# A change to a kernel

A Trainium2 kernel in raw Bass. Each change is traced through the code before it is run; then its result is given, and at the end why.

## The inputs

From the reference program:

~~~python
kernel_name = 'mk_xattn_seq_d1_seqx_r2_3674f1'
~~~

The reference program's inputs, by name, type and shape:

~~~text
x: float32 [16, 256, 2048]
ctx_4096: float32 [16, 256, 2048]
mask_Bx1x4096_ff1: float32 [16, 1, 2048]
L0_xattn_W_in: float32 [768, 256]
L0_xattn_b_in: float32 [768]
L0_xattn_W_out: float32 [256, 256]
L0_xattn_b_out: float32 [256]
~~~

## The kernel

This version passes the check below.

~~~python
from contextlib import ExitStack
import concourse.bass as bass
from concourse import mybir
F32 = mybir.dt.float32
F32R = mybir.dt.float32r
F16 = mybir.dt.float16
BF16 = mybir.dt.bfloat16
ALU = mybir.AluOpType
ACT = mybir.ActivationFunctionType
AX = mybir.AxisListType
P = 128
N, C, T = 16, 256, 2048
HEADS, CHUNK = 8, 64
DH = C // HEADS
G = C // P
UNIT = 512
STEP = 128
UB = T // UNIT
SB = T // STEP
SU = UNIT // STEP
CU = UNIT // CHUNK
UNITS, STEPS = N * UB, N * SB
HI, LO = 0, 1
EPS = 1e-5
NEG = -1e9
SCALE = 1.0 / DH ** 0.5
NEG_PARTS = (-998244352.0, -1753088.0, -2560.0)
FIRST = -12
LOOP_AT = 26
LOOPS = N - 3
LAST = STEPS + 15
class At:
    def __init__(self, b, i):
        self.b, self.i = b, i
        self.fixed = isinstance(b, int)
    def item(self, lag, period, per_batch, total):
        i = self.i - lag
        if i % period:
            return None
        n = i // period
        if self.fixed:
            return n if 0 <= self.b * per_batch + n < total else None
        assert 0 <= n and (LOOPS - 1) * per_batch + n < total
        return n
    def count(self, per_batch, n):
        return self.b * per_batch + n
def wait(eng, at, sem, per_batch, n, times=1):
    value = at.b * (per_batch * times) + n * times
    if at.fixed and value <= 0:
        return
    assert at.fixed or n > 0
    eng.wait_ge(sem, value)
def wait_all(eng, at, waits, registers):
    values = [(sem, at.b * (per_batch * times) + n * times) for sem, per_batch, n, times in waits]
    if at.fixed:
        values = [(sem, value) for sem, value in values if value > 0]
    else:
        assert all(n > 0 for _, _, n, _ in waits)
        for (sem, value), register in zip(values, registers):
            eng.reg_mov(register, value)
        values = [(sem, register) for (sem, _), register in zip(values, registers)]
    for sem, value in values:
        eng.wait_ge(sem, value)
def all_steps(eng, step):
    for i in range(FIRST, LOOP_AT):
        step(At(0, i))
    with eng.Fori(0, LOOPS) as b:
        for i in range(LOOP_AT, LOOP_AT + SB):
            step(At(b, i))
    for i in range(LOOP_AT, LAST - LOOPS * SB):
        step(At(LOOPS, i))
def build(nc, x, ctx_in, masks, w_in, b_in, w_out, b_out, out):
    es = ExitStack()
    with es:
        def sb(name, shape, dt):
            return es.enter_context(nc.sbuf_tensor(name, shape, dt))
        def sem(name):
            return es.enter_context(nc.semaphore(name))
        es.enter_context(nc.allow_non_contiguous_dma(reason="bias vectors, once"))
        w_rows = sb("w_rows", [P, 3 * G, C], F32)
        wo_rows = sb("wo_rows", [P, G, C], F32)
        w_t = sb("w_t", [P, 4 * G * G, P], F32)
        w_hi = sb("w_hi", [P, 4 * G * G, P], F32R)
        w_lo = sb("w_lo", [P, 4 * G * G, P], F32R)
        b_in_col = sb("b_in_col", [P, 3 * G], F32)
        b_out_col = sb("b_out_col", [P, G], F32)
        q_bias = sb("q_bias", [P, G], F32)
        y_bias = sb("y_bias", [P, G], F32)
        ident = sb("ident", [P, P], F32)
        neg_w = sb("neg_w", [P, P], BF16)
        minus_half, minus_one, eps = (sb(name, [P, G], F32) for name in ("minus_half", "minus_one", "eps"))
        ctx_raw = [sb(f"ctx_raw{i}", [P, G, UNIT], F32) for i in range(2)]
        ctx_hi = [sb(f"ctx_hi{i}", [P, G, UNIT], F32R) for i in range(2)]
        ctx_lo = [sb(f"ctx_lo{i}", [P, G, UNIT], F32R) for i in range(2)]
        x_sb = [sb(f"x_sb{i}", [P, G, UNIT], F32) for i in range(2)]
        mask = [sb(f"mask{i}", [P, UNIT], F32) for i in range(4)]
        masked = [sb(f"masked{i}", [P, UNIT], BF16) for i in range(2)]
        q_sb = [sb(f"q_sb{i}", [P, 2, G, CU, 2 * CHUNK], F16) for i in range(2)]
        k_whole = [sb(f"k_whole{g}", [P, UNIT], F32) for g in range(G)]
        k_dense = [sb(f"k_dense{g}", [P, 2, UNIT], F16) for g in range(G)]
        k_sb = [sb(f"k_sb{i}", [P, G, 2, 2, UNIT], F16) for i in range(2)]
        v_sb = [sb(f"v_sb{i}", [P, 2, CU, 4 * 2 * CHUNK], F16) for i in range(2)]
        row_max = [sb(f"row_max{i}", [P, 8], F32) for i in range(2)]
        row_sum = [sb(f"row_sum{i}", [P, 8], F32) for i in range(2)]
        row_inv = [sb(f"row_inv{i}", [P, 8], F32) for i in range(4)]
        probs = [sb(f"probs{i}", [P, 4 * P], F32) for i in range(4)]
        pt_hi = [sb(f"pt_hi{i}", [P, 4 * P], F16) for i in range(2)]
        pt_lo = [sb(f"pt_lo{i}", [P, 4 * P], F16) for i in range(2)]
        o_hi = [sb(f"o_hi{i}", [P, G, UNIT], F32R) for i in range(2)]
        o_lo = [sb(f"o_lo{i}", [P, G, UNIT], F32R) for i in range(2)]
        o_whole = [sb(f"o_whole{i}", [P, G, UNIT // 2], F32) for i in range(2)]
        y_sb = [sb(f"y_sb{i}", [P, UNIT], F32) for i in range(2)]
        z_sb = sb("z_sb", [P, UB, G, UNIT], F32)
        stats = sb("stats", [P, G, UB, 6], F32)
        mean_var = sb("mean_var", [P, G, 2], F32)
        var_eps = sb("var_eps", [P, G], F32)
        rstd = sb("rstd", [P, G], F32)
        shift = sb("shift", [P, G], F32)
        out_sb = [sb(f"out_sb{i}", [P, UNIT], F32) for i in range(4)]
        def bank(name):
            return es.enter_context(nc.psum_tensor(name, [P, UNIT], F32))
        qk_bank = bank("qk_bank")
        vy_bank = bank("vy_bank")
        s_bank = [bank(f"s_bank{i}") for i in range(2)]
        t_bank = [bank(f"t_bank{i}") for i in range(2)]
        o_bank = [bank(f"o_bank{i}") for i in range(2)]
        w_loaded, consts_ready, w_turned, w_copied, w_split, w_hi_done = (
            sem("w_loaded"), sem("consts_ready"), sem("w_turned"), sem("w_copied"), sem("w_split"), sem("w_hi_done"))
        q_bias_ready, y_bias_psum, y_bias_ready = sem("q_bias_ready"), sem("y_bias_psum"), sem("y_bias_ready")
        ident_zeroed, neg_zeroed = sem("ident_zeroed"), sem("neg_zeroed")
        q_zeroed, k_zeroed, v_zeroed = sem("q_zeroed"), sem("k_zeroed"), sem("v_zeroed")
        ctx_loaded = [sem(f"ctx_loaded{i}") for i in range(2)]
        x_loaded = [sem(f"x_loaded{i}") for i in range(2)]
        mask_loaded = [sem(f"mask_loaded{i}") for i in range(4)]
        k_spread = [sem(f"k_spread{i}") for i in range(2)]
        out_free = [sem(f"out_free{i}") for i in range(4)]
        ctx_hi_done, ctx_lo_done, masked_done = sem("ctx_hi_done"), sem("ctx_lo_done"), sem("masked_done")
        qk_proj, qk_hi_done = sem("qk_proj"), sem("qk_hi_done")
        k_lo_done, q_lo_done = sem("k_lo_done"), sem("q_lo_done")
        v_proj, v_hi_done, v_lo_done = sem("v_proj"), sem("v_hi_done"), sem("v_lo_done")
        scored, max_done, shifted, exp_done = sem("scored"), sem("max_done"), sem("shifted"), sem("exp_done")
        sum_done, inv_done, normed = sem("sum_done"), sem("inv_done"), sem("normed")
        turned, pt_hi_done, pt_lo_done = sem("turned"), sem("pt_hi_done"), sem("pt_lo_done")
        attended, o_hi_done, o_lo_done = sem("attended"), sem("o_hi_done"), sem("o_lo_done")
        y_proj, y_masked, z_done = sem("y_proj"), sem("y_masked"), sem("z_done")
        aggregated, rstd_chain, rstd_done = sem("aggregated"), sem("rstd_chain"), sem("rstd_done")
        out_done = sem("out_done")
        def w_block(matrix, co, ci):
            return (matrix * G + co) * G + ci
        def scores_of(at, lag=0):
            return at.item(lag, 1, SB, STEPS)
        def qk_of(at, lag=0):
            return at.item(-5 + lag, 1, SB, UNITS * 4)
        def v_of(at, lag=0):
            return at.item(-2 + lag, 2, SB // 2, UNITS * 2)
        def o_of(at):
            return at.item(6, 2, SB // 2, UNITS * 2)
        def y_of(at, lag=0):
            return at.item(9 + lag, 2, SB // 2, UNITS * G)
        def ctx_load_of(at):
            return at.item(-12, 4, UB, UNITS)
        def ctx_split_of(at, ci):
            return at.item(-7 + ci, 4, UB, UNITS)
        def mask_load_of(at):
            return at.item(-3, 4, UB, UNITS)
        def masked_of(at):
            return at.item(-1, 4, UB, UNITS)
        def x_load_of(at):
            return at.item(5, 4, UB, UNITS)
        def rstd_of(at):
            return at.item(25, SB, 1, N)
        def out_of(at, lag=0):
            for v in range(UB):
                n = at.item(26 + lag + v, SB, 1, N)
                if n is not None:
                    return n, v
            return None
        def o_tile(h):
            return o_bank[h % 2][:, :].rearrange("p (g t) -> p g t", g=G)
        def v_moves(v, half, part):
            moves = []
            psum = vy_bank[:, :].rearrange("p (a h s d) -> p a h s d", h=2 * G, s=2, d=DH)
            chunks = v_sb[v % 2][:, part, :, :].rearrange("p (a b) (h w) -> p a b h w", b=2, w=2 * CHUNK)
            for ab in range(2):
                for slot in range(2):
                    dst = chunks[64 * slot:64 * slot + 64, 2 * half:2 * half + 2, ab, :, DH * slot:DH * slot + DH]
                    moves.append((dst, psum[64 * ab:64 * ab + 64, :, :, slot, :]))
            return [(k == 3, m) for k, m in enumerate(moves)]
        block = es.enter_context(nc.Block())
        @block.sync
        def _(sp):
            sp.dma_start(w_rows[:, :, :], w_in.rearrange("(t p) c -> p t c", p=P)).then_inc(w_loaded, 16)
            sp.dma_start(wo_rows[:, :, :], w_out.rearrange("(t p) c -> p t c", p=P)).then_inc(w_loaded, 16)
            sp.dma_start(b_in_col[:, :], b_in.rearrange("(t p) -> p t", p=P)).then_inc(w_loaded, 16)
            sp.dma_start(b_out_col[:, :], b_out.rearrange("(t p) -> p t", p=P)).then_inc(w_loaded, 16)
            ctx_v = ctx_in.rearrange("n (g p) t -> n p g t", p=P)
            x_v = x.rearrange("n (g p) t -> n p g t", p=P)
            out_v = out.rearrange("n (g p) t -> n g p t", p=P)
            def tokens(v):
                t0 = v % UB * UNIT
                return slice(t0, t0 + UNIT)
            registers = [sp.alloc_register(f"wait{k}") for k in range(5)]
            def step(at):
                spread, waits = None, []
                j = qk_of(at, 1)
                if j is not None and j % 4 < G:
                    spread = v, g = j // 4, j % 4
                    if at.fixed and at.b == 0 and v < 2 and g == 0:
                        sp.wait_ge(k_zeroed, v + 1)
                    waits += [(k_lo_done, UB * G, v * G + g + 1, 1), (scored, SB, (v - 1) * SU, 1)]
                v_ctx, v_mask, v_x = ctx_load_of(at), mask_load_of(at), x_load_of(at)
                if v_ctx is not None:
                    waits.append((ctx_lo_done, UB * G, (v_ctx - 1) * G, 1))
                if v_mask is not None:
                    waits.append((y_masked, UB * G, (v_mask - 3) * G, 1))
                if v_x is not None:
                    waits.append((z_done, UB * G, (v_x - 1) * G, 1))
                wait_all(sp, at, waits, registers)
                if spread is not None:
                    v, g = spread
                    for quad in range(4):
                        rows = slice(DH * quad, DH * (quad + 1))
                        sp.dma_start(k_sb[v % 2][rows, g, :, quad % 2, :], k_dense[g][rows, :, :]) \
                          .then_inc(k_spread[v % 2], 16)
                if v_ctx is not None:
                    v = v_ctx
                    sp.dma_start(ctx_raw[v % 2][:, :, :], ctx_v[at.b + v // UB, :, :, tokens(v)]) \
                      .then_inc(ctx_loaded[v % 2], 16)
                if v_mask is not None:
                    v = v_mask
                    row = masks[at.b + v // UB, :, tokens(v)]
                    sp.dma_start(mask[v % 4][:, :], row.to_broadcast([P, UNIT])).then_inc(mask_loaded[v % 4], 16)
                if v_x is not None:
                    v = v_x
                    sp.dma_start(x_sb[v % 2][:, :, :], x_v[at.b + v // UB, :, :, tokens(v)]) \
                      .then_inc(x_loaded[v % 2], 16)
                bv = out_of(at, 1)
                if bv is not None:
                    n, v = bv
                    for g in range(G):
                        m = v * G + g
                        wait(sp, at, out_done, UB * G, n * UB * G + m + 1)
                        sp.dma_start(out_v[at.b + n, g, :, tokens(v)], out_sb[m % 4][:, :]) \
                          .then_inc(out_free[m % 4], 16)
            all_steps(sp, step)
            for s in out_free:
                sp.wait_ge(s, 16 * N * UB * G // 4 + 16)
        @block.gpsimd
        def _(pool):
            pool.memset(ident[:, :], 0.0).then_inc(ident_zeroed, 1)
            for tile, value in ((minus_half, -0.5), (minus_one, -1.0), (eps, EPS)):
                pool.memset(tile[:, :], value).then_inc(consts_ready, 1)
            pool.wait_ge(ident_zeroed, 1)
            pool.affine_select(out=ident[:, :], in_=ident[:, :], compare_op=ALU.not_equal, fill=1.0, base=0,
                               pattern=[[-1, P]], channel_multiplier=1).then_inc(consts_ready, 1)
            for i in range(2):
                pool.memset(k_sb[i][:, :, :, :, :].bitcast(F32), 0.0).then_inc(k_zeroed, 1)
            def step(at):
                r = scores_of(at, 2)
                if r is not None:
                    wait(pool, at, inv_done, SB, r + 1)
                    p3 = probs[r % 4][:, :].rearrange("p (a k) -> p a k", k=CHUNK)
                    inv = row_inv[r % 4][:, :].unsqueeze(2).to_broadcast([P, 8, CHUNK])
                    pool.tensor_tensor(p3, p3, inv, ALU.mult).then_inc(normed, 1)
                j = qk_of(at, 1)
                if j is not None and j % 4 < G:
                    v, g = j // 4, j % 4
                    wait(pool, at, qk_hi_done, SB, j + 1)
                    pool.tensor_tensor(k_dense[g][:, LO, :], k_whole[g][:, :], k_dense[g][:, HI, :], ALU.subtract) \
                        .then_inc(k_lo_done, 1)
                h = o_of(at)
                if h is not None:
                    v, cols = h // 2, slice(256 * (h % 2), 256 * (h % 2) + 256)
                    wait(pool, at, o_hi_done, SB // 2, h + 1)
                    pool.tensor_tensor(o_lo[v % 2][:, :, cols], o_whole[h % 2][:, :, :],
                                       o_hi[v % 2][:, :, cols].bitcast(F32), ALU.subtract).then_inc(o_lo_done, 1)
                y = y_of(at, 1)
                if y is not None:
                    v, g = y // G, y % G
                    wait(pool, at, y_masked, UB * G, y + 1)
                    if g == 0:
                        wait(pool, at, x_loaded[v % 2], UB // 2, v // 2 + 1, 16)
                    wait(pool, at, out_done, UB * G, y - UB * G + 1)
                    pool.tensor_tensor(z_sb[:, v % UB, g, :], y_sb[y % 2][:, :], x_sb[v % 2][:, g, :], ALU.add) \
                        .then_inc(z_done, 1)
                for ci in range(G):
                    v = ctx_split_of(at, ci)
                    if v is not None:
                        wait(pool, at, ctx_hi_done, UB, v + 1)
                        pool.tensor_tensor(ctx_lo[v % 2][:, ci, :], ctx_raw[v % 2][:, ci, :],
                                           ctx_hi[v % 2][:, ci, :].bitcast(F32), ALU.subtract).then_inc(ctx_lo_done, 1)
                n = rstd_of(at)
                if n is not None:
                    wait(pool, at, aggregated, 1, n + 1)
                    wait(pool, at, out_done, UB * G, n * UB * G)
                    pool.tensor_tensor(var_eps[:, :], mean_var[:, :, 1], eps[:, :], ALU.add).then_inc(rstd_chain, 1)
                    wait(pool, at, rstd_chain, 1, n + 1)
                    pool.tensor_tensor(rstd[:, :], var_eps[:, :], minus_half[:, :], ALU.pow).then_inc(rstd_done, 1)
                    wait(pool, at, rstd_done, 3, 3 * n + 1)
                    pool.tensor_tensor(shift[:, :], mean_var[:, :, 0], rstd[:, :], ALU.mult).then_inc(rstd_done, 1)
                    wait(pool, at, rstd_done, 3, 3 * n + 2)
                    pool.tensor_tensor(shift[:, :], shift[:, :], minus_one[:, :], ALU.mult).then_inc(rstd_done, 1)
            pool.wait_ge(k_zeroed, 2)
            all_steps(pool, step)
        @block.scalar
        def _(act):
            for s in out_free:
                act.sem_inc(s, 16)
            act.wait_ge(w_loaded, 64)
            nc.scalar.mul(q_bias[:, :], b_in_col[:, 0:G], SCALE).then_inc(q_bias_ready, 1)
            for m in range(4):
                act.wait_ge(w_turned, m + 1)
                src = (s_bank + t_bank)[m]
                nc.scalar.activation(w_t[:, 4 * m:4 * m + 4, :], src[:, :].rearrange("p (a c) -> p a c", c=P), ACT.Copy,
                                     scale=SCALE if m == 0 else 1.0).then_inc(w_copied, 1)
                act.wait_ge(w_copied, m + 1)
                nc.scalar.activation(w_hi[:, 4 * m:4 * m + 4, :], w_t[:, 4 * m:4 * m + 4, :], ACT.Copy) \
                    .then_inc(w_hi_done, 1)
            act.wait_ge(q_bias_ready, 1)
            def step(at):
                w = v_of(at, 1)
                if w is not None:
                    v, half = w // 2, w % 2
                    if at.fixed and at.b == 0 and v < 2 and half == 0:
                        act.wait_ge(v_zeroed, v + 1)
                    wait(act, at, v_proj, SB // 2, w + 1)
                    wait(act, at, attended, SB, 2 * (w - 4) + 2)
                    for last, (dst, src) in v_moves(v, half, HI):
                        ins = nc.scalar.activation(dst, src, ACT.Copy)
                        if last:
                            ins.then_inc(v_hi_done, 1)
                r = scores_of(at, 3)
                if r is not None:
                    wait(act, at, turned, SB, r + 1)
                    wait(act, at, attended, SB, r - 1)
                    nc.scalar.activation(pt_hi[r % 2][:, :], t_bank[r % 2][:, :], ACT.Copy).then_inc(pt_hi_done, 1)
                h = o_of(at)
                if h is not None:
                    v, half = h // 2, h % 2
                    wait(act, at, attended, SB, 2 * h + 2)
                    wait(act, at, y_proj, UB * G, (v - 1) * G)
                    wait(act, at, o_lo_done, SB // 2, h - 1)
                    nc.scalar.activation(o_whole[h % 2][:, :, :], o_tile(h), ACT.Copy)
                    nc.scalar.activation(o_hi[v % 2][:, :, 256 * half:256 * half + 256], o_tile(h), ACT.Copy) \
                        .then_inc(o_hi_done, 1)
                r = scores_of(at, 1)
                if r is not None:
                    wait(act, at, shifted, SB, r + 1)
                    nc.scalar.activation(probs[r % 4][:, :], probs[r % 4][:, :], ACT.Exp).then_inc(exp_done, 1)
                bv = out_of(at)
                if bv is not None:
                    n, v = bv
                    wait(act, at, rstd_done, 3, 3 * n + 3)
                    for g in range(G):
                        m = v * G + g
                        wait(act, at, out_free[m % 4], 2, 2 * n + m // 4 + 1, 16)
                        nc.scalar.activation(out_sb[m % 4][:, :], z_sb[:, v, g, :], ACT.Identity,
                                             bias=shift[:, g:g + 1], scale=rstd[:, g:g + 1]).then_inc(out_done, 1)
                j = qk_of(at)
                if j is not None:
                    v, g = j // 4, j % 2
                    wait(act, at, qk_proj, SB, j + 1)
                    if j % 4 < G:
                        bias = b_in_col[:, G + g:G + g + 1]
                        wait(act, at, k_lo_done, UB * G, (v - 1) * G + g + 1)
                        nc.scalar.activation(k_whole[g][:, :], qk_bank[:, :], ACT.Identity, bias=bias)
                        wait(act, at, k_spread[(v - 1) % 2], UB // 2, (v + 1) // 2, 16 * 4 * G)
                        nc.scalar.activation(k_dense[g][:, HI, :], qk_bank[:, :], ACT.Identity, bias=bias) \
                            .then_inc(qk_hi_done, 1)
                    else:
                        if at.fixed and at.b == 0 and v < 2 and g == 0:
                            act.wait_ge(q_zeroed, v + 1)
                        wait(act, at, scored, SB, (v - 1) * SU)
                        for up in range(2):
                            rows, cols = slice(64 * up, 64 * up + 64), slice(CHUNK * up, CHUNK * up + CHUNK)
                            ins = nc.scalar.activation(
                                q_sb[v % 2][rows, HI, g, :, cols],
                                qk_bank[rows, :].rearrange("p (c t) -> p c t", t=CHUNK), ACT.Identity,
                                bias=q_bias[rows, g:g + 1])
                        ins.then_inc(qk_hi_done, 1)
                v = ctx_split_of(at, 0)
                if v is not None:
                    wait(act, at, ctx_loaded[v % 2], UB // 2, v // 2 + 1, 16)
                    wait(act, at, v_proj, SB // 2, 2 * (v - 1))
                    nc.scalar.activation(ctx_hi[v % 2][:, :, :], ctx_raw[v % 2][:, :, :], ACT.Copy) \
                        .then_inc(ctx_hi_done, 1)
            all_steps(act, step)
        @block.vector
        def _(dve):
            dve.memset(neg_w[:, :], 0.0).then_inc(neg_zeroed, 1)
            dve.wait_ge(neg_zeroed, 1)
            for r, part in enumerate(NEG_PARTS):
                dve.memset(neg_w[32 * r:32 * r + 1, :], part).then_inc(consts_ready, 1)
            for i in range(2):
                dve.memset(q_sb[i][:, :, :, :, :].bitcast(F32), 0.0).then_inc(q_zeroed, 1)
                dve.memset(v_sb[i][:, :, :, :].bitcast(F32), 0.0).then_inc(v_zeroed, 1)
            for m in range(4):
                dve.wait_ge(w_hi_done, m + 1)
                dve.tensor_tensor(w_lo[:, 4 * m:4 * m + 4, :], w_t[:, 4 * m:4 * m + 4, :],
                                  w_hi[:, 4 * m:4 * m + 4, :].bitcast(F32), ALU.subtract).then_inc(w_split, 1)
            dve.wait_ge(y_bias_psum, 1)
            dve.tensor_tensor(y_bias[:, :], o_bank[0][:, 0:G], b_out_col[:, :], ALU.add).then_inc(y_bias_ready, 1)
            dve.wait_ge(y_bias_ready, 1)
            def step(at):
                j = qk_of(at, 1)
                if j is not None and j % 4 >= G:
                    v, g = j // 4, j % 2
                    wait(dve, at, qk_hi_done, SB, j + 1)
                    for up in range(2):
                        rows, cols = slice(64 * up, 64 * up + 64), slice(CHUNK * up, CHUNK * up + CHUNK)
                        ins = dve.scalar_tensor_tensor(
                            out=q_sb[v % 2][rows, LO, g, :, cols],
                            in0=qk_bank[rows, :].rearrange("p (c t) -> p c t", t=CHUNK),
                            scalar=q_bias[rows, g:g + 1], in1=q_sb[v % 2][rows, HI, g, :, cols],
                            op0=ALU.add, op1=ALU.subtract)
                    ins.then_inc(q_lo_done, 1)
                r = scores_of(at, 2)
                if r is not None:
                    p3 = probs[r % 4][:, :].rearrange("p (a k) -> p a k", k=CHUNK)
                    wait(dve, at, exp_done, SB, r + 1)
                    dve.tensor_reduce(row_sum[r % 2][:, :], p3, AX.X, ALU.add).then_inc(sum_done, 1)
                    wait(dve, at, sum_done, SB, r + 1)
                    wait(dve, at, normed, SB, r - 3)
                    dve.reciprocal(row_inv[r % 4][:, :], row_sum[r % 2][:, :]).then_inc(inv_done, 1)
                r = scores_of(at, 1)
                if r is not None:
                    s3 = s_bank[r % 2][:, :].rearrange("p (a k) -> p a k", k=CHUNK)
                    p3 = probs[r % 4][:, :].rearrange("p (a k) -> p a k", k=CHUNK)
                    wait(dve, at, scored, SB, r + 1)
                    dve.tensor_reduce(row_max[r % 2][:, :], s3, AX.X, ALU.max).then_inc(max_done, 1)
                    wait(dve, at, max_done, SB, r + 1)
                    wait(dve, at, turned, SB, r - 3)
                    dve.tensor_tensor(p3, s3, row_max[r % 2][:, :].unsqueeze(2).to_broadcast([P, 8, CHUNK]),
                                      ALU.subtract).then_inc(shifted, 1)
                w = v_of(at, 1)
                if w is not None:
                    v, half = w // 2, w % 2
                    wait(dve, at, v_hi_done, SB // 2, w + 1)
                    for (last, (dst, src)), (_, (hi, _)) in zip(v_moves(v, half, LO), v_moves(v, half, HI)):
                        ins = dve.tensor_tensor(dst, src, hi, ALU.subtract)
                        if last:
                            ins.then_inc(v_lo_done, 1)
                y = y_of(at, 1)
                if y is not None:
                    v, g = y // G, y % G
                    wait(dve, at, y_proj, UB * G, y + 1)
                    if g == 0:
                        wait(dve, at, mask_loaded[v % 4], UB // 4, v // 4 + 1, 16)
                    wait(dve, at, z_done, UB * G, y - 1)
                    dve.scalar_tensor_tensor(out=y_sb[y % 2][:, :], in0=vy_bank[:, :], scalar=y_bias[:, g:g + 1],
                                             in1=mask[v % 4][:, :], op0=ALU.add, op1=ALU.mult).then_inc(y_masked, 1)
                r = scores_of(at, 3)
                if r is not None:
                    wait(dve, at, pt_hi_done, SB, r + 1)
                    dve.tensor_tensor(pt_lo[r % 2][:, :], t_bank[r % 2][:, :], pt_hi[r % 2][:, :], ALU.subtract) \
                       .then_inc(pt_lo_done, 1)
                v = masked_of(at)
                if v is not None:
                    wait(dve, at, mask_loaded[v % 4], UB // 4, v // 4 + 1, 16)
                    wait(dve, at, scored, SB, (v - 1) * SU)
                    dve.tensor_scalar(masked[v % 2][:, :], mask[v % 4][:, :], 0.0, 0.0, ALU.is_gt, ALU.is_equal) \
                       .then_inc(masked_done, 1)
                y = y_of(at, 2)
                if y is not None:
                    v, g = y // G, y % G
                    last = y % (UB * G) == UB * G - 1
                    wait(dve, at, z_done, UB * G, y + 1)
                    if last:
                        wait(dve, at, rstd_done, 3, 3 * (y // (UB * G)))
                    dve.bn_stats(stats[:, g, v % UB, :], z_sb[:, v % UB, g, :])
                    if last:
                        dve.drain()
                        for g in range(G):
                            ins = dve.bn_aggr(mean_var[:, g, :], stats[:, g, :, :])
                        ins.then_inc(aggregated, 1)
            all_steps(dve, step)
        @block.tensor
        def _(pe):
            pe.wait_ge(w_loaded, 64)
            pe.wait_ge(consts_ready, 4 + len(NEG_PARTS))
            for m in range(4):
                rows = w_rows if m < 3 else wo_rows
                for co in range(G):
                    for ci in range(G):
                        k = co * G + ci
                        src = rows[:, m * G + co if m < 3 else co, ci * P:(ci + 1) * P]
                        ins = nc.tensor.transpose((s_bank + t_bank)[m][:, k * P:(k + 1) * P], src, ident[:, :])
                ins.then_inc(w_turned, 1)
            pe.wait_ge(w_copied, 4)
            for co in range(G):
                for ci in range(G):
                    ins = nc.tensor.matmul(o_bank[0][:, co:co + 1], w_t[:, w_block(3, co, ci), :],
                                           b_in_col[:, 2 * G + ci:2 * G + ci + 1], start=ci == 0, stop=ci == G - 1)
            ins.then_inc(y_bias_psum, 1)
            pe.wait_ge(w_split, 4)
            pe.wait_ge(y_bias_ready, 1)
            def project(dst, matrix, co, hi, lo):
                passes = [(w, a) for w, a in ((w_hi, hi), (w_lo, hi), (w_hi, lo))]
                for k, (w, a) in enumerate(passes):
                    for ci in range(G):
                        ins = nc.tensor.matmul(dst, w[:, w_block(matrix, co, ci), :], a[:, ci, :],
                                               start=k == 0 and ci == 0, stop=k == 2 and ci == G - 1)
                return ins
            def step(at):
                r = scores_of(at, 3)
                if r is not None:
                    wait(pe, at, normed, SB, r + 1)
                    wait(pe, at, pt_lo_done, SB, r - 1)
                    for k in range(4):
                        ins = nc.tensor.transpose(t_bank[r % 2][:, k * P:(k + 1) * P],
                                                  probs[r % 4][:, k * P:(k + 1) * P], ident[:, :])
                    ins.then_inc(turned, 1)
                r = scores_of(at)
                if r is not None:
                    v, q = r // SU, r % SU
                    if q == 0:
                        wait(pe, at, q_lo_done, UB * G, (v + 1) * G)
                        wait(pe, at, k_spread[v % 2], UB // 2, v // 2 + 1, 16 * 4 * G)
                        wait(pe, at, masked_done, UB, v + 1)
                    wait(pe, at, shifted, SB, r - 1)
                    cols = masked[v % 2][:, q * STEP:(q + 1) * STEP].rearrange("p (c t) -> p c t", t=CHUNK)
                    nc.tensor.matmul(
                        s_bank[r % 2][:, :].rearrange("p (c a t) -> p c a t", c=2, t=CHUNK), neg_w[:, :],
                        cols.unsqueeze(2).to_broadcast([P, 2, 4, CHUNK]),
                        start=True, stop=False, skip_group_check=True)
                    for c in range(2):
                        chunk = 2 * q + c
                        for g in range(G):
                            dst = s_bank[r % 2][:, (c * G + g) * P:(c * G + g + 1) * P]
                            for k, (a, b) in enumerate(((HI, HI), (HI, LO), (LO, HI))):
                                ins = nc.tensor.matmul(
                                    dst, q_sb[v % 2][:, a, g, chunk, :],
                                    k_sb[v % 2][:, g, b, :, chunk * CHUNK:(chunk + 1) * CHUNK],
                                    start=False, stop=k == 2, skip_group_check=True)
                    ins.then_inc(scored, 1)
                j = qk_of(at)
                if j is not None:
                    v = j // 4
                    if j % 4 == 0:
                        wait(pe, at, ctx_lo_done, UB * G, (v + 1) * G)
                    if 0 < j % 4 <= G:
                        wait(pe, at, qk_hi_done, SB, j)
                    else:
                        wait(pe, at, q_lo_done, UB * G, v * G + (j % 4 == 3))
                    project(qk_bank[:, :], 1 if j % 4 < G else 0, j % 2, ctx_hi[v % 2], ctx_lo[v % 2]) \
                        .then_inc(qk_proj, 1)
                w = v_of(at)
                if w is not None:
                    v, half = w // 2, w % 2
                    wait(pe, at, y_masked, UB * G, w - 5)
                    for a in range(2):
                        t0 = 256 * half + P * a
                        dst = vy_bank[:, C * a:C * a + C]
                        for k, (c, m) in enumerate(((ctx_hi, w_hi), (ctx_hi, w_lo), (ctx_lo, w_hi))):
                            for ci in range(G):
                                wv = m[:, w_block(2, 0, ci):w_block(2, 1, ci) + 1:G, :]
                                ins = nc.tensor.matmul(dst.rearrange("p (a c) -> p a c", a=G),
                                                       c[v % 2][:, ci, t0:t0 + P], wv,
                                                       start=k == 0 and ci == 0, stop=k == 2 and ci == G - 1)
                    ins.then_inc(v_proj, 1)
                y = y_of(at)
                if y is not None:
                    v, g = y // G, y % G
                    wait(pe, at, o_lo_done, SB // 2, 2 * v + 2)
                    if at.fixed:
                        pe.wait_ge(v_lo_done, min(at.count(SB // 2, y + 6), 2 * UNITS))
                        wait(pe, at, y_masked, UB * G, y)
                    else:
                        wait(pe, at, v_lo_done, SB // 2, y + 6)
                    project(vy_bank[:, :], 3, g, o_hi[v % 2], o_lo[v % 2]).then_inc(y_proj, 1)
                r = scores_of(at, 4)
                if r is not None:
                    v, q = r // SU, r % SU
                    wait(pe, at, pt_lo_done, SB, r + 1)
                    if q % 2 == 0:
                        wait(pe, at, v_lo_done, SB // 2, 2 * v + q // 2 + 1)
                        wait(pe, at, o_hi_done, SB // 2, r // 2 - 1)
                    for c in range(2):
                        chunk = 2 * q + c
                        for g in range(G):
                            t0 = (q % 2) * STEP + c * CHUNK
                            dst = o_tile(r // 2)[:, g, t0:t0 + CHUNK]
                            k = 0
                            for low in range(2):
                                pcol = (c * G + g) * P + low * CHUNK
                                vcol = g * 4 * CHUNK + low * CHUNK
                                for part, pt in ((HI, pt_hi), (LO, pt_hi), (HI, pt_lo)):
                                    ins = nc.tensor.matmul(dst, v_sb[v % 2][:, part, chunk, vcol:vcol + P],
                                                           pt[r % 2][:, pcol:pcol + CHUNK],
                                                           start=k == 0, stop=k == 5)
                                    k += 1
                    ins.then_inc(attended, 1)
            all_steps(pe, step)
_INS = ['x', 'ctx_4096', 'mask_Bx1x4096_ff1', 'L0_xattn_W_in', 'L0_xattn_b_in', 'L0_xattn_W_out', 'L0_xattn_b_out']
_OUTS = [((N, C, T), 'float32')]
def kernel(**inputs):
    import numpy as _np
    import concourse.bacc as _bacc
    from concourse import mybir as _mybir
    from concourse.bass_utils import run_bass_kernel_spmd as _run
    nc = _bacc.Bacc("TRN2", target_bir_lowering=False, num_devices=1)
    arrays, args = {}, []
    for name in _INS:
        a = _np.ascontiguousarray(inputs[name])
        arrays[f"in_{name}_dram"] = a
        args.append(nc.dram_tensor(f"in_{name}_dram", a.shape, _mybir.dt.from_np(a.dtype), kind="ExternalInput").ap())
    for i, (shape, dtype) in enumerate(_OUTS):
        dt = _mybir.dt.from_np(_np.dtype(dtype))
        args.append(nc.dram_tensor(f"out_{i}_dram", shape, dt, kind="ExternalOutput").ap())
    build(nc, *args)
    r = _run(nc, [arrays], core_ids=[0])
    got = tuple(r.results[0][f"out_{i}_dram"] for i in range(len(_OUTS)))
    return got[0]
~~~

## The check

Each version is built for the chip and then run in the instruction-level simulator with its race detector on. The run must end, and the outputs must be finite and agree with the reference within bounds. A version can fail by a data race, a semaphore race, a deadlock, NaN or inf, wrong values, a read of memory that it has not written, or a refusal by the build. The simulator fills memory that was never written with NaN and refuses most reads of bytes that still belong to an earlier tile.

## Change 1, to the kernel above

~~~diff
--- before.py
+++ after.py
@@ -26,7 +26,7 @@
 SCALE = 1.0 / DH ** 0.5
 NEG_PARTS = (-998244352.0, -1753088.0, -2560.0)
 FIRST = -12
-LOOP_AT = 26
+LOOP_AT = 27
 LOOPS = N - 3
 LAST = STEPS + 15
 class At:
@@ -88,7 +88,8 @@
         y_bias = sb("y_bias", [P, G], F32)
         ident = sb("ident", [P, P], F32)
         neg_w = sb("neg_w", [P, P], BF16)
-        minus_half, minus_one, eps = (sb(name, [P, G], F32) for name in ("minus_half", "minus_one", "eps"))
+        minus_half, minus_one, eps, zero = (
+            sb(name, [P, G], F32) for name in ("minus_half", "minus_one", "eps", "zero"))
         ctx_raw = [sb(f"ctx_raw{i}", [P, G, UNIT], F32) for i in range(2)]
         ctx_hi = [sb(f"ctx_hi{i}", [P, G, UNIT], F32R) for i in range(2)]
         ctx_lo = [sb(f"ctx_lo{i}", [P, G, UNIT], F32R) for i in range(2)]
@@ -159,8 +160,8 @@
             return at.item(9 + lag, 2, SB // 2, UNITS * G)
         def ctx_load_of(at):
             return at.item(-12, 4, UB, UNITS)
-        def ctx_split_of(at, ci):
-            return at.item(-7 + ci, 4, UB, UNITS)
+        def ctx_split_of(at):
+            return at.item(-6, 4, UB, UNITS)
         def mask_load_of(at):
             return at.item(-3, 4, UB, UNITS)
         def masked_of(at):
@@ -248,7 +249,7 @@
         @block.gpsimd
         def _(pool):
             pool.memset(ident[:, :], 0.0).then_inc(ident_zeroed, 1)
-            for tile, value in ((minus_half, -0.5), (minus_one, -1.0), (eps, EPS)):
+            for tile, value in ((minus_half, -0.5), (minus_one, -1.0), (eps, EPS), (zero, 0.0)):
                 pool.memset(tile[:, :], value).then_inc(consts_ready, 1)
             pool.wait_ge(ident_zeroed, 1)
             pool.affine_select(out=ident[:, :], in_=ident[:, :], compare_op=ALU.not_equal, fill=1.0, base=0,
@@ -256,36 +257,22 @@
             for i in range(2):
                 pool.memset(k_sb[i][:, :, :, :, :].bitcast(F32), 0.0).then_inc(k_zeroed, 1)
             def step(at):
-                r = scores_of(at, 2)
-                if r is not None:
-                    wait(pool, at, inv_done, SB, r + 1)
-                    p3 = probs[r % 4][:, :].rearrange("p (a k) -> p a k", k=CHUNK)
-                    inv = row_inv[r % 4][:, :].unsqueeze(2).to_broadcast([P, 8, CHUNK])
-                    pool.tensor_tensor(p3, p3, inv, ALU.mult).then_inc(normed, 1)
                 j = qk_of(at, 1)
                 if j is not None and j % 4 < G:
                     v, g = j // 4, j % 4
                     wait(pool, at, qk_hi_done, SB, j + 1)
                     pool.tensor_tensor(k_dense[g][:, LO, :], k_whole[g][:, :], k_dense[g][:, HI, :], ALU.subtract) \
                         .then_inc(k_lo_done, 1)
-                h = o_of(at)
-                if h is not None:
-                    v, cols = h // 2, slice(256 * (h % 2), 256 * (h % 2) + 256)
-                    wait(pool, at, o_hi_done, SB // 2, h + 1)
-                    pool.tensor_tensor(o_lo[v % 2][:, :, cols], o_whole[h % 2][:, :, :],
-                                       o_hi[v % 2][:, :, cols].bitcast(F32), ALU.subtract).then_inc(o_lo_done, 1)
-                y = y_of(at, 1)
-                if y is not None:
-                    v, g = y // G, y % G
-                    wait(pool, at, y_masked, UB * G, y + 1)
-                    if g == 0:
-                        wait(pool, at, x_loaded[v % 2], UB // 2, v // 2 + 1, 16)
-                    wait(pool, at, out_done, UB * G, y - UB * G + 1)
-                    pool.tensor_tensor(z_sb[:, v % UB, g, :], y_sb[y % 2][:, :], x_sb[v % 2][:, g, :], ALU.add) \
-                        .then_inc(z_done, 1)
-                for ci in range(G):
-                    v = ctx_split_of(at, ci)
-                    if v is not None:
+                r = scores_of(at, 2)
+                if r is not None:
+                    wait(pool, at, inv_done, SB, r + 1)
+                    p3 = probs[r % 4][:, :].rearrange("p (a k) -> p a k", k=CHUNK)
+                    inv = row_inv[r % 4][:, :].unsqueeze(2).to_broadcast([P, 8, CHUNK])
+                    pool.tensor_tensor(p3, p3, inv, ALU.mult).then_inc(normed, 1)
+                v = ctx_split_of(at)
+                if v is not None:
+                    wait(pool, at, ctx_hi_done, UB, v + 1)
+                    for ci in range(G):
                         wait(pool, at, ctx_hi_done, UB, v + 1)
                         pool.tensor_tensor(ctx_lo[v % 2][:, ci, :], ctx_raw[v % 2][:, ci, :],
                                            ctx_hi[v % 2][:, ci, :].bitcast(F32), ALU.subtract).then_inc(ctx_lo_done, 1)
@@ -300,6 +287,27 @@
                     pool.tensor_tensor(shift[:, :], mean_var[:, :, 0], rstd[:, :], ALU.mult).then_inc(rstd_done, 1)
                     wait(pool, at, rstd_done, 3, 3 * n + 2)
                     pool.tensor_tensor(shift[:, :], shift[:, :], minus_one[:, :], ALU.mult).then_inc(rstd_done, 1)
+                y = y_of(at, 1)
+                if y is not None:
+                    v, g = y // G, y % G
+                    wait(pool, at, y_masked, UB * G, y + 1)
+                    if g == 0:
+                        wait(pool, at, x_loaded[v % 2], UB // 2, v // 2 + 1, 16)
+                    wait(pool, at, out_done, UB * G, y - UB * G + 1)
+                    pool.tensor_tensor(z_sb[:, v % UB, g, :], y_sb[y % 2][:, :], x_sb[v % 2][:, g, :], ALU.add) \
+                        .then_inc(z_done, 1)
+                v = masked_of(at)
+                if v is not None:
+                    wait(pool, at, mask_loaded[v % 4], UB // 4, v // 4 + 1, 16)
+                    wait(pool, at, scored, SB, (v - 1) * SU)
+                    pool.tensor_tensor(masked[v % 2][:, :], mask[v % 4][:, :], zero[:, 0:1].to_broadcast([P, UNIT]),
+                                       ALU.is_le).then_inc(masked_done, 1)
+                h = o_of(at)
+                if h is not None:
+                    v, cols = h // 2, slice(256 * (h % 2), 256 * (h % 2) + 256)
+                    wait(pool, at, o_hi_done, SB // 2, h + 1)
+                    pool.tensor_tensor(o_lo[v % 2][:, :, cols], o_whole[h % 2][:, :, :],
+                                       o_hi[v % 2][:, :, cols].bitcast(F32), ALU.subtract).then_inc(o_lo_done, 1)
             pool.wait_ge(k_zeroed, 2)
             all_steps(pool, step)
         @block.scalar
@@ -329,11 +337,12 @@
                         ins = nc.scalar.activation(dst, src, ACT.Copy)
                         if last:
                             ins.then_inc(v_hi_done, 1)
-                r = scores_of(at, 3)
-                if r is not None:
-                    wait(act, at, turned, SB, r + 1)
-                    wait(act, at, attended, SB, r - 1)
-                    nc.scalar.activation(pt_hi[r % 2][:, :], t_bank[r % 2][:, :], ACT.Copy).then_inc(pt_hi_done, 1)
+                v = ctx_split_of(at)
+                if v is not None:
+                    wait(act, at, ctx_loaded[v % 2], UB // 2, v // 2 + 1, 16)
+                    wait(act, at, v_proj, SB // 2, 2 * (v - 1))
+                    nc.scalar.activation(ctx_hi[v % 2][:, :, :], ctx_raw[v % 2][:, :, :], ACT.Copy) \
+                        .then_inc(ctx_hi_done, 1)
                 h = o_of(at)
                 if h is not None:
                     v, half = h // 2, h % 2
@@ -356,6 +365,11 @@
                         wait(act, at, out_free[m % 4], 2, 2 * n + m // 4 + 1, 16)
                         nc.scalar.activation(out_sb[m % 4][:, :], z_sb[:, v, g, :], ACT.Identity,
                                              bias=shift[:, g:g + 1], scale=rstd[:, g:g + 1]).then_inc(out_done, 1)
+                r = scores_of(at, 3)
+                if r is not None:
+                    wait(act, at, turned, SB, r + 1)
+                    wait(act, at, attended, SB, r - 1)
+                    nc.scalar.activation(pt_hi[r % 2][:, :], t_bank[r % 2][:, :], ACT.Copy).then_inc(pt_hi_done, 1)
                 j = qk_of(at)
                 if j is not None:
                     v, g = j // 4, j % 2
@@ -378,12 +392,6 @@
                                 qk_bank[rows, :].rearrange("p (c t) -> p c t", t=CHUNK), ACT.Identity,
                                 bias=q_bias[rows, g:g + 1])
                         ins.then_inc(qk_hi_done, 1)
-                v = ctx_split_of(at, 0)
-                if v is not None:
-                    wait(act, at, ctx_loaded[v % 2], UB // 2, v // 2 + 1, 16)
-                    wait(act, at, v_proj, SB // 2, 2 * (v - 1))
-                    nc.scalar.activation(ctx_hi[v % 2][:, :, :], ctx_raw[v % 2][:, :, :], ACT.Copy) \
-                        .then_inc(ctx_hi_done, 1)
             all_steps(act, step)
         @block.vector
         def _(dve):
@@ -402,6 +410,37 @@
             dve.tensor_tensor(y_bias[:, :], o_bank[0][:, 0:G], b_out_col[:, :], ALU.add).then_inc(y_bias_ready, 1)
             dve.wait_ge(y_bias_ready, 1)
             def step(at):
+                r = scores_of(at, 1)
+                if r is not None:
+                    s3 = s_bank[r % 2][:, :].rearrange("p (a k) -> p a k", k=CHUNK)
+                    wait(dve, at, scored, SB, r + 1)
+                    dve.tensor_reduce(row_max[r % 2][:, :], s3, AX.X, ALU.max).then_inc(max_done, 1)
+                r = scores_of(at, 2)
+                if r is not None:
+                    p3 = probs[r % 4][:, :].rearrange("p (a k) -> p a k", k=CHUNK)
+                    wait(dve, at, exp_done, SB, r + 1)
+                    dve.tensor_reduce(row_sum[r % 2][:, :], p3, AX.X, ALU.add).then_inc(sum_done, 1)
+                y = y_of(at, 3)
+                if y is not None:
+                    v, g = y // G, y % G
+                    last = y % (UB * G) == UB * G - 1
+                    wait(dve, at, z_done, UB * G, y + 1)
+                    if last:
+                        wait(dve, at, rstd_done, 3, 3 * (y // (UB * G)))
+                    dve.bn_stats(stats[:, g, v % UB, :], z_sb[:, v % UB, g, :])
+                    if last:
+                        dve.drain()
+                        for g in range(G):
+                            ins = dve.bn_aggr(mean_var[:, g, :], stats[:, g, :, :])
+                        ins.then_inc(aggregated, 1)
+                r = scores_of(at, 1)
+                if r is not None:
+                    s3 = s_bank[r % 2][:, :].rearrange("p (a k) -> p a k", k=CHUNK)
+                    p3 = probs[r % 4][:, :].rearrange("p (a k) -> p a k", k=CHUNK)
+                    wait(dve, at, max_done, SB, r + 1)
+                    wait(dve, at, turned, SB, r - 3)
+                    dve.tensor_tensor(p3, s3, row_max[r % 2][:, :].unsqueeze(2).to_broadcast([P, 8, CHUNK]),
+                                      ALU.subtract).then_inc(shifted, 1)
                 j = qk_of(at, 1)
                 if j is not None and j % 4 >= G:
                     v, g = j // 4, j % 2
@@ -416,22 +455,14 @@
                     ins.then_inc(q_lo_done, 1)
                 r = scores_of(at, 2)
                 if r is not None:
-                    p3 = probs[r % 4][:, :].rearrange("p (a k) -> p a k", k=CHUNK)
-                    wait(dve, at, exp_done, SB, r + 1)
-                    dve.tensor_reduce(row_sum[r % 2][:, :], p3, AX.X, ALU.add).then_inc(sum_done, 1)
                     wait(dve, at, sum_done, SB, r + 1)
                     wait(dve, at, normed, SB, r - 3)
                     dve.reciprocal(row_inv[r % 4][:, :], row_sum[r % 2][:, :]).then_inc(inv_done, 1)
-                r = scores_of(at, 1)
-                if r is not None:
-                    s3 = s_bank[r % 2][:, :].rearrange("p (a k) -> p a k", k=CHUNK)
-                    p3 = probs[r % 4][:, :].rearrange("p (a k) -> p a k", k=CHUNK)
-                    wait(dve, at, scored, SB, r + 1)
-                    dve.tensor_reduce(row_max[r % 2][:, :], s3, AX.X, ALU.max).then_inc(max_done, 1)
-                    wait(dve, at, max_done, SB, r + 1)
-                    wait(dve, at, turned, SB, r - 3)
-                    dve.tensor_tensor(p3, s3, row_max[r % 2][:, :].unsqueeze(2).to_broadcast([P, 8, CHUNK]),
-                                      ALU.subtract).then_inc(shifted, 1)
+                r = scores_of(at, 4)
+                if r is not None:
+                    wait(dve, at, pt_hi_done, SB, r + 1)
+                    dve.tensor_tensor(pt_lo[r % 2][:, :], t_bank[r % 2][:, :], pt_hi[r % 2][:, :], ALU.subtract) \
+                       .then_inc(pt_lo_done, 1)
                 w = v_of(at, 1)
                 if w is not None:
                     v, half = w // 2, w % 2
@@ -449,35 +480,11 @@
                     wait(dve, at, z_done, UB * G, y - 1)
                     dve.scalar_tensor_tensor(out=y_sb[y % 2][:, :], in0=vy_bank[:, :], scalar=y_bias[:, g:g + 1],
                                              in1=mask[v % 4][:, :], op0=ALU.add, op1=ALU.mult).then_inc(y_masked, 1)
-                r = scores_of(at, 3)
-                if r is not None:
-                    wait(dve, at, pt_hi_done, SB, r + 1)
-                    dve.tensor_tensor(pt_lo[r % 2][:, :], t_bank[r % 2][:, :], pt_hi[r % 2][:, :], ALU.subtract) \
-                       .then_inc(pt_lo_done, 1)
-                v = masked_of(at)
-                if v is not None:
-                    wait(dve, at, mask_loaded[v % 4], UB // 4, v // 4 + 1, 16)
-                    wait(dve, at, scored, SB, (v - 1) * SU)
-                    dve.tensor_scalar(masked[v % 2][:, :], mask[v % 4][:, :], 0.0, 0.0, ALU.is_gt, ALU.is_equal) \
-                       .then_inc(masked_done, 1)
-                y = y_of(at, 2)
-                if y is not None:
-                    v, g = y // G, y % G
-                    last = y % (UB * G) == UB * G - 1
-                    wait(dve, at, z_done, UB * G, y + 1)
-                    if last:
-                        wait(dve, at, rstd_done, 3, 3 * (y // (UB * G)))
-                    dve.bn_stats(stats[:, g, v % UB, :], z_sb[:, v % UB, g, :])
-                    if last:
-                        dve.drain()
-                        for g in range(G):
-                            ins = dve.bn_aggr(mean_var[:, g, :], stats[:, g, :, :])
-                        ins.then_inc(aggregated, 1)
             all_steps(dve, step)
         @block.tensor
         def _(pe):
             pe.wait_ge(w_loaded, 64)
-            pe.wait_ge(consts_ready, 4 + len(NEG_PARTS))
+            pe.wait_ge(consts_ready, 5 + len(NEG_PARTS))
             for m in range(4):
                 rows = w_rows if m < 3 else wo_rows
                 for co in range(G):
@@ -558,16 +565,6 @@
                                                        c[v % 2][:, ci, t0:t0 + P], wv,
                                                        start=k == 0 and ci == 0, stop=k == 2 and ci == G - 1)
                     ins.then_inc(v_proj, 1)
-                y = y_of(at)
-                if y is not None:
-                    v, g = y // G, y % G
-                    wait(pe, at, o_lo_done, SB // 2, 2 * v + 2)
-                    if at.fixed:
-                        pe.wait_ge(v_lo_done, min(at.count(SB // 2, y + 6), 2 * UNITS))
-                        wait(pe, at, y_masked, UB * G, y)
-                    else:
-                        wait(pe, at, v_lo_done, SB // 2, y + 6)
-                    project(vy_bank[:, :], 3, g, o_hi[v % 2], o_lo[v % 2]).then_inc(y_proj, 1)
                 r = scores_of(at, 4)
                 if r is not None:
                     v, q = r // SU, r % SU
@@ -590,6 +587,16 @@
                                                            start=k == 0, stop=k == 5)
                                     k += 1
                     ins.then_inc(attended, 1)
+                y = y_of(at)
+                if y is not None:
+                    v, g = y // G, y % G
+                    wait(pe, at, o_lo_done, SB // 2, 2 * v + 2)
+                    if at.fixed:
+                        pe.wait_ge(v_lo_done, min(at.count(SB // 2, y + 6), 2 * UNITS))
+                        wait(pe, at, y_masked, UB * G, y)
+                    else:
+                        wait(pe, at, v_lo_done, SB // 2, y + 6)
+                    project(vy_bank[:, :], 3, g, o_hi[v % 2], o_lo[v % 2]).then_inc(y_proj, 1)
             all_steps(pe, step)
 _INS = ['x', 'ctx_4096', 'mask_Bx1x4096_ff1', 'L0_xattn_W_in', 'L0_xattn_b_in', 'L0_xattn_W_out', 'L0_xattn_b_out']
 _OUTS = [((N, C, T), 'float32')]
~~~

### Trace

1. Hunks in order.
   - `LOOP_AT` goes 26 to 27.
   - New SBUF tile `zero`, [P, G] F32.
   - `ctx_split_of` loses `ci` and uses lag -6.
   - Pool: memset of `zero`; order becomes k_lo, normed, ctx_lo (both ci), rstd, z, masked (new here), o_lo.
   - Scalar: ctx_hi goes near the front, pt_hi goes after out.
   - Vector: row_max, row_sum, bn_stats (lag 3), shifted, q_lo, reciprocal, pt_lo (lag 4), v_lo, y_masked; masked is removed.
   - Tensor: `consts_ready` target 5 + 3; y projection goes after attended.

2. `LOOP_AT = 27`. The loop runs i = 27..42, b = 0..12; the tail has b = 13, i = 27..62, so global steps end at 208 + 62 = 270. Do the non-fixed asserts hold? bn_stats of the last y in a batch falls at 12 + 2·15 = 42, waiting `rstd_done` at 3·1 > 0. At i = 26 the value would be 3·0, but 26 is now unrolled. rstd falls at i = 41 with n = 1, so `out_done` 8 > 0. z at i = 28 has y = 9, giving 2. The largest ctx load is n = 13 at i = 40: 48 + 13 = 61 < 64. The latest items are bn y = 127 at 266, rstd at 265, out at 269, store at 270, pt_lo of 255 at 259: all inside. Sixteen is a multiple of every buffer period used per step, so static slots still match.

3. `zero`. It is 8 bytes per partition. `consts_ready` counts four pool memsets, one affine_select and three vector memsets: 8, equal to 5 + 3. Can the first masked (v = 0, step -1) read `zero` before its memset lands? The Trainium skill's GpSimd page says consecutive Pool instructions are no barrier between cores; that does not settle a read by the same core, so an actual edge is looked for. Pool's ctx_lo at step -6 waits `ctx_hi_done` 1; scalar issued that after `w_turned`, which the tensor engine raised after `consts_ready` 8. That chain covers the memset before step -1.

4. masked on Pool: `tensor_tensor(... ALU.is_le)`, mask F32 in SBUF, `zero` broadcast, BF16 SBUF output; no PSUM operand. Old result: (mask > 0) == 0; new: mask <= 0. These agree on finite masks. The waits moved with it: `mask_loaded[v % 4]` and `scored` (v-1)·4. For v = 2, 4 scored means unit 0 no longer reads `masked[0]`. Does the mask reload still follow Pool's read? Load v waits `y_masked` for unit v-4; that needs y_proj, o_lo, attended, scored, and scored needs `masked_done` of v-4. The reuse of that DMA semaphore is likewise ordered after Pool's wait.

5. ctx split. Unit v: ctx_hi and ctx_lo at step 4v-6; first consumer is qk j = 4v at step 4v-5, waiting `ctx_lo_done` 2v+2. Scalar waits `v_proj` 2(v-1), so unit v-2 has finished with `ctx_hi[v % 2]`, its qk matmuls having been issued earlier on the in-order tensor engine. Reload at 4v-12 waits `ctx_lo_done` 2(v-1), raised at step 4v-14. The second `wait` inside the ci loop merely repeats.

6. pt_lo at lag 4. Tensor transposes r into `t_bank[r % 2]` after `pt_lo_done` r-1, so pt_lo of r-2 has read it: r = 10 at step 13 needs pt_lo(8), vector step 12. pt_hi(10) waits `attended` 9, so attended(8) has read both pt tiles; pt_lo(10) waits `pt_hi_done` 11. attended(10) at step 14 needs pt_lo(10), vector step 14, whose predecessors are scalar step 13 and scored(13). Scalar's pt_hi touches the other t_bank unless ordered by `pt_hi_done`. No bank meeting appears.

7. Vector split of statistics. row_max(r) raises `max_done`, and shifted still waits it before reading; row_sum and the reciprocal keep `sum_done`. The skill's VectorE page warns that the DRAIN after every DVE op does not make a read-after-write safe, and these semaphores are present. Overwrite of `row_max[r % 2]`: scored(r) waited shifted(r-2). Overwrite of `row_sum[r % 2]`: `inv_done` of r-2 feeds normed(r-2), and transposing it precedes scores(r+1) on the tensor engine; does this precede row_sum(r)? The reciprocal of r-2 is two vector steps earlier, ahead of step r+1's shifted(r); exp(r) waits for that, and row_sum(r) waits for `exp_done`.

8. rstd versus bn_stats. Pool at step 25 waits `aggregated` 1, raised by vector at step 26. Is that a cycle? Vector step 26 before bn_stats needs scored(25), exp(24) and z of y = 7. z is Pool step 24. exp(24) is scalar step 25, before any out, and needs shifted(24), vector step 25. scored(25) needs normed(22), Pool step 24, and shifted(23). Vector step 25 needs normed(20), turned(20), pt_hi(21), v_hi(13): none at or after Pool's rstd. K spreading for unit 6 used Pool steps 20 and 21, and masked(6) step 23. So vector reaches bn_stats and Pool is released.

9. Step 26 afterwards. Scalar out (y = 0) waits `rstd_done` 3 from Pool step 25; Pool z for y = 8 waits `out_done` 1 from scalar step 26 and `y_masked` 9 from vector step 26. Scalar reaches out after ctx_hi(8), o(h = 10) needing attended(21) from tensor step 25, and exp(25) needing shifted(25). Vector's y_masked(8) needs y_proj(8), tensor step 25, which needs `o_lo_done` 10 from the end of Pool step 24. None needs Pool's step-26 z. Later batches repeat this with `out_done` 8n satisfied; step 41 is the same pattern.

10. y after attended. At odd i the projection waits v_lo of w = (i+1)/2, vector step i, fed by scalar v_hi at step i; attended(i-4) needs pt_lo, earlier in that vector step. At even i, v_proj waits y_masked of y = (i-10)/2, vector step i, whose pt_lo needs only scalar step i-1. vy_bank still alternates under `v_lo_done` and `y_masked`. q_lo for j % 4 = 3 and 0 is vector step i after shifted(i-1), which needs only scored(i-1).

11. o_lo last in Pool and ctx_hi before o on scalar. `o_lo_done` 2v+2 comes at Pool step 4v+8, y at 4v+9. Overwrite of o_hi waits `y_proj` (v-1)·2, tensor step 4v+3 against scalar step 4v+6. z data outlives the later bn_stats, since z(y+8) waits out of y, after aggregation.

12. No fault was found. The riskiest new access is Pool's masked reading `zero` and the mask tile; the `ctx_hi_done` chain and the `mask_loaded` wait close it. The riskiest ordering, rstd at 25 against aggregation at 26, closes because bn_stats now precedes shifted in the vector step. The forecast is a pass, with remaining doubt on the legality of `is_le` on Pool, on which the Trainium skill does not say.

Verdict before the run: it passes the check (chance of passing: 85 in 100).

### Result

The version was refused by the build.

~~~text
AssertionError: tensor_tensor on nc.gpsimd: is_le with in0 dt.float32, in1 dt.float32 and out dt.bfloat16 has no Pool-engine datapath: with a floating-point out the Pool engine runs only pow, or add, subtract and mult on floating-point inputs (neuron-cc: NCC_IBIR766 "the Pool engine only supports pow/add/subtract/mult for float TensorTensor", or NCC_IXCG966 / NCC_IXCG083 when in0 is a 32- or 64-bit integer); use nc.vector.tensor_tensor
  line 249, in build: @block.gpsimd
  line 312, in _: all_steps(pool, step)
  line 66, in all_steps: step(At(0, i))
  line 303, in step: pool.tensor_tensor(masked[v % 2][:, :], mask[v % 4][:, :], zero[:, 0:1].to_broadcast([P, UNIT]),
~~~

## Trying a fix

The build refuses `pool.tensor_tensor` in the moved `masked` block: `is_le` with `in0` and `in1` float32 and `out` bfloat16 has no Pool datapath. With a floating-point output, a Pool `tensor_tensor` runs only pow, or add, subtract and mult on floating-point inputs. `mask` and `zero` are F32 and `masked` is BF16, so the first unrolled call of `step` that meets `masked_of` fails, before any run. Step 4 compared values and memory; step 12 left the operation's legality as a doubt. One repair is to run this comparison on an engine whose `tensor_tensor` has it. An arithmetic substitute on Pool would rest on mask values that are not printed. The Vector engine, which the message names, keeps `is_le` and `zero`; the end of its step suits the original waits. The other printed Pool `tensor_tensor` calls use allowed operations.

~~~diff
--- before.py
+++ after.py
@@ -297,10 +297,4 @@
                     pool.tensor_tensor(z_sb[:, v % UB, g, :], y_sb[y % 2][:, :], x_sb[v % 2][:, g, :], ALU.add) \
                         .then_inc(z_done, 1)
-                v = masked_of(at)
-                if v is not None:
-                    wait(pool, at, mask_loaded[v % 4], UB // 4, v // 4 + 1, 16)
-                    wait(pool, at, scored, SB, (v - 1) * SU)
-                    pool.tensor_tensor(masked[v % 2][:, :], mask[v % 4][:, :], zero[:, 0:1].to_broadcast([P, UNIT]),
-                                       ALU.is_le).then_inc(masked_done, 1)
                 h = o_of(at)
                 if h is not None:
@@ -481,4 +475,10 @@
                     dve.scalar_tensor_tensor(out=y_sb[y % 2][:, :], in0=vy_bank[:, :], scalar=y_bias[:, g:g + 1],
                                              in1=mask[v % 4][:, :], op0=ALU.add, op1=ALU.mult).then_inc(y_masked, 1)
+                v = masked_of(at)
+                if v is not None:
+                    wait(dve, at, mask_loaded[v % 4], UB // 4, v // 4 + 1, 16)
+                    wait(dve, at, scored, SB, (v - 1) * SU)
+                    dve.tensor_tensor(masked[v % 2][:, :], mask[v % 4][:, :], zero[:, 0:1].to_broadcast([P, UNIT]),
+                                      ALU.is_le).then_inc(masked_done, 1)
             all_steps(dve, step)
         @block.tensor
~~~

The refused Pool operation is gone. The Vector engine's setup wait on `w_hi_done` follows all eight `consts_ready` increments, so `zero` is written. Unit v is masked at Vector step 4v-1, and scores need it at Tensor step 4v; that Vector step needs no later Tensor work. Mask reload follows `y_masked`, later on the same queue. The remaining risk is a fault in the reordered steps that the build error hid, but the traced cycles close, so a pass is likely. Chance of passing: 88 in 100.

The patched version passed the check.

The run confirms that the Vector engine takes `is_le` with a BF16 output and that the rest of the reordering passes; the patched version was not run on a chip. The patch cures the fault for the check. It gives up moving `masked` to Pool, but keeps `zero`. The reuse of `vy_bank` at w = 1, 3 and 5 rests only on where `masked` stands; `v_proj` could wait for `v_lo_done`.

## Why change 1 failed

The deciding rule comes from the message: a Pool `tensor_tensor` with a floating-point output has a short arithmetic list of operators, and a comparison is not on it, whatever memory the operands lie in. Before the change, `dve.tensor_scalar` with `ALU.is_gt` and `ALU.is_equal` kept the comparison off Pool. No semaphore or loop state matters to this refusal.

On a chip. The build refuses this version, so no program exists and nothing reaches a chip.

The trace in hindsight. Step 4 checked the operands' memories and the values, but not whether Pool runs the operator; step 12 left that as a doubt. Every earlier Pool `tensor_tensor` is plain arithmetic, and the old comparison stood on Vector, which called for weighing the operator itself.

Step 10 is also false: "vy_bank still alternates under `v_lo_done` and `y_masked`". For w = 1, 3, 5 the wait `wait(pe, at, y_masked, UB * G, w - 5)` has a value <= 0 and is skipped. In the original, `masked_done` closed this: Vector issued `masked` after v_lo in steps -1, 3 and 7, and the scores of steps 0, 4 and 8 waited for it before the next v_proj.

With `masked` on Pool that cover is gone, and the `q_lo_done` that those scores wait for comes before v_lo. For w = 2 and 4 the wait is skipped too, but the qk projection of the same Tensor step waits for a q_lo that Vector issues after the v_lo in question. So v_proj(1) may overwrite `vy_bank` while v_lo(0) reads it: a likely data race, which the refused build never ran. The patched version has the cover again, because its `masked` comes after v_lo at the end of Vector's step, though the fix did not name this.

Step 12 gives a wrong reason: the order of rstd and aggregation does not close "because bn_stats now precedes shifted". Nothing in Vector step 26 waits for Pool work after rstd, so it would close with bn_stats at the end of that step too. Two smaller slips change no outcome. In step 8 the wait for `normed` is for a count of 20, which is normed(19) in that step's numbering. In step 10, shifted(i-1) needs more than scored(i-1): it also waits for an earlier `turned`, and row_sum and bn_stats stand before it in the queue with waits of their own.

To carry over. When an elementwise instruction with a floating-point output moves to Pool as a `tensor_tensor`, check its ALU operator and input dtypes against the set that Pool runs, not only the memory that its operands lie in. When a semaphore's producer moves to another engine, list what its old place in the queue also ordered, above all where a `wait` is skipped for values <= 0.
